# A change to a kernel

A Trainium2 kernel in raw Bass. Each change is traced through the code before it is run; then its result is given, and at the end why.

## The inputs

From the reference program:

~~~python
kernel_name = 'mk_metaformer_d1_conv_nchw256_r2_3c3033'
~~~

The reference program's inputs, by name, type and shape:

~~~text
x: float32 [1, 128, 40, 40]
L0_conv_w_qkv: float32 [384, 128]
L0_conv_b_qkv: float32 [384]
L0_conv_w_proj: float32 [128, 128]
L0_conv_b_proj: float32 [128]
L0_ffn_router_w: float32 [8, 128]
L0_ffn_w1: float32 [8, 128, 128]
L0_ffn_b1: float32 [8, 128]
L0_ffn_w2: float32 [8, 128, 128]
L0_ffn_b2: float32 [8, 128]
~~~

## The kernel

This version passes the check below. Parts that the changes do not touch are left out, as marked.

~~~python
from contextlib import ExitStack
import numpy as np
import concourse.bass as bass
from concourse import mybir
F32 = mybir.dt.float32
I32 = mybir.dt.int32
ALU = mybir.AluOpType
ACT = mybir.ActivationFunctionType
AX = mybir.AxisListType.X
C = 128
HEADS = 8
HC = C // HEADS
SZ = 40
L = SZ * SZ
K = 17
PAD = K // 2
K2 = K * K
PS = SZ + 2 * PAD
# ... lines 19 to 21 left out
NU = 9
# ... lines 23 to 28 left out
Q = 400
NQ = L // Q
NB = 3
NC3 = 3 * C + K
KTW = NU * C + K
GW = 26
YP = SZ + 2 * 8 - 1
NCC = HC - 1
KH = SZ + 8
# ... lines 38 to 42 left out
KIMX = PS * (PS + 1)
NX = SZ + NCC - 1
GX = NX * (PS + 1)
# ... lines 46 to 50 left out
GIMG = (SZ - 1) * PS + SZ + NCC
# ... lines 52 to 56 left out
PN = PL + PW * SZ + 4
NR = 23
E8 = 8
TT = 100
NT = L // TT
# ... lines 62 to 73 stand in the diff
BYPE = 3
NLINK = 17
def lanes():
    s = C - 1 - np.arange(C)
    co = 97 * s % C
    assert ((K2 * co) % C == s).all()
    return s, co, K2 * co // C
def consts():
# ... lines 82 to 95 left out
    d = (p[:, None] + np.arange(TKW)[None]) % K
    t["turn1"] = d == 0
    t["turn2"] = d < 2
    t["ident"] = p[:, None] == np.arange(2 * C)[None] % C
    l = base[:, None] + np.arange(4)[None]
    dy, dx = l // K - PAD, l % K - PAD
# ... lines 102 to 120 left out
    off, at, parts = 0, {}, []
# ... lines 122 to 154 left out
def program(nc, x_in, wq_t, wqr_t, wk_t, wv_t, wp_t, bq_rot, bq_n, bkv, bproj, rw_t, w1, b1_t, w2, b2, ctab, out):
    with ExitStack() as ctx:
# ... lines 157 to 162 left out
        def v(t, off, *dims, parts=C, p0=0):
            pitch = t[:].ap[0][0]
            return bass.AP(t[:].tensor, t[:].offset + p0 * pitch + off, [[pitch, parts]] + [list(d) for d in dims])
# ... lines 166 to 168 left out
        def cv(name, *dims, off=0, parts=C):
            o, n = CAT[name]
            return v(con, o + off, *(dims or [(1, n)]), parts=parts)
        kimg, vimg = sb("kimg", IMGP), sb("vimg", IMGP)
        xt, xln = sb("xt", 3 * NCC * SZ), sb("xln", NCC * XE)
        qrot, sbd = sb("qrot", SZ * YP), sb("sbd", SZ * YP)
        ebs = sb("ebs", L + 2 * NU * C)
        ebd, skb = ebs[:, 0:L], ebs[:, L:L + 2 * NU * C]
        wide = sb("wide", L + NX * SZ)
        frot = wide[:, 0:L]
# ... lines 179 to 192 left out
        slabs = sb("slabs", 2 * NU * C + 2 * KTW + 4 * 8 * KH + 2 * 8 * KH)
        kt = [slabs[:, i * KTW:(i + 1) * KTW] for i in range(2)]
        a0 = 2 * KTW
        sv = [slabs[:, a0 + i * NU * C:a0 + (i + 1) * NU * C] for i in range(2)]
        a0 += 2 * NU * C
        inj, wsplit, wb = [[slabs[:, a0 + (2 * j + i) * 8 * KH:a0 + (2 * j + i + 1) * 8 * KH] for i in range(2)]
                           for j in range(3)]
        scn, exb = sb("scn", 2 * NB * NC3), sb("exb", 2 * NB * NC3)
# ... lines 201 to 205 left out
        prb = sb("prb", 2 * L)
        pr = [prb[:, i * L:(i + 1) * L] for i in range(2)]
        kh = [prb[:, i * KTW:(i + 1) * KTW] for i in range(2)]
        kx = prb[:, 0:KIMX]
        qb.append(sb("qb2", NCC * XE))
        kprod = [xt[:, i * NCC * SZ:(i + 1) * NCC * SZ] for i in range(3)]
        gk = [[v(scn, i * GX0 * (PS + 1), (1, GX0 * (PS + 1))) for i in range(2)],
              [v(sv[0], i * (GX - GX0 * (PS + 1)), (1, GX - GX0 * (PS + 1))) for i in range(2)]]
        wq2, wqr, wk, wv, wp = sb("wq2", 2 * C), sb("wqr", C), sb("wk", C), sb("wv", C), sb("wp", C)
        gv, gv_own = zt, qb[1]
# ... lines 216 to 219 left out
        w1s, w2s = [qb[1][:, i * E8 * C:(i + 1) * E8 * C] for i in range(2)]
        mean_w = sb("mean_w", C)
        epst = sb("epst", 4)
        stat = sb("stat", 2 * NT)
        hb = [v((kimg, vimg)[e // 4], e % 4 * Q, (1, Q)) for e in range(E8)]
# ... lines 225 to 232 stand in the diff
        kimd, vimd = dram("kimd", (C + 2 * HC + 1) * KIMX), dram("vimd", (C + 2 * HC) * IMGP)
        qd = dram("qd", C * L)
        zsl = dram("zsl", (NZK + NZV) * ZBUF + GAP)
        frd = dram("frd", 2 * C * L)
        combd = dram("combd", E8 * L)
        names = """x_in w_q w_kv w_late consts const_set zero_img zero_buf gaps_in
            mean_ready centred sq_ready var_ready std_ready rstd_ready rstd_spread normed
            k_ready v_ready k_copied v_copied qn_ready qn_copied qn_out
            bq_scaled qy_ready qy_copied qr_ready qr_copied
            kx_zero kx_copied kx_out vim_out vim_in dk_ready gv_ready qb_zero kmul kadd
# ... lines 243 to 249 stand in the diff
        zstored = [sem(f"zstored{i}") for i in range(2)]
        zskewed = [sem(f"zskewed{i}") for i in range(2)]
        stored = [sem(f"stored{i}") for i in range(2)]
        skewv = [sem(f"skewv{i}") for i in range(2)]
# ... lines 254 to 256 left out
        nat_in = [sem(f"nat_in{k}") for k in range(NQ)]
# ... lines 258 to 260 left out
        TURNED = []
        for k in range(NQ):
            TURNED.append([])
            for y in range(10 * k, 10 * k + 10):
                if not TURNED[k] or K * y // C != K * TURNED[k][-1][0] // C:
                    TURNED[k].append([y, y])
                TURNED[k][-1][1] = y + 1
# ... lines 268 to 271 left out
        def store_slab(eng, b, src, done):
            eng.dma_start(dv(zsl, zrow(b), (SLAB, C), (1, SLAB)), src[:]).then_inc(done, 16)
# ... lines 274 to 279 left out
        def images_in(eng, d, before, own, done):
            n = 8 * NCC
            eng.dma_start(v(before, 0, (1, GIMG), parts=n),
                          dv(d, (2 * HC + 1) * IMGP + 17 * PS + K + 1 - HC, (IMGP + 1, NCC), (HC * IMGP, 8), (1, GIMG))
                          ).then_inc(done, 16)
            eng.dma_start(v(own, 0, (1, GIMG), parts=n),
                          dv(d, K + 1 - HC, (IMGP + 1, NCC), (HC * IMGP, 8), (1, GIMG))).then_inc(done, 16)
        def edges_in(eng, part):
            a, n = ((0, GX0), (GX0, NX - GX0))[part]
            for dst, row in zip(gk[part], (2 * HC + 1, 0)):
                eng.dma_start(v(dst, 0, (1, n * (PS + 1)), parts=8 * NCC),
                              dv(kimd, row * KIMX + (K + 1 - HC + a) * (PS + 1), (KIMX + PS + 1, NCC), (HC * KIMX, 8),
                                 (1, n * (PS + 1)))).then_inc(gk_in[part], 16)
        def live(cc):
            return 8 * (NCC - cc)
        def vgroup(k, j):
            return sum(VD[:k]) + j
        def vlate(k, j):
            return sum(VGROUPS - n for n in VD[:k]) + j - VD[k]
        def members(j):
# ... lines 300 to 305 stand in the diff
            return CT * PHASES[p][0], CT * len(PHASES[p])
        def rt_(p, i, *dims):
            n = tiles_of(p)[1]
            return v(lg, (0, 300, 600)[p] + i * n * 8, *(dims or [(8, n), (1, 8)]), parts=TT)
# ... lines 310 to 333 left out
        mm = nc.tensor.matmul
# ... lines 335 to 337 left out
        def _(sp):
# ... lines 339 to 360 left out
            def q_load(c, g):
# ... lines 362 to 366 left out
                for cc in range(*GROUPS[g]):
                    n = NCC - cc
                    sp.dma_start(v(qb[c & 1], cc * XE, (1, XE), parts=8 * n),
                                 dv(qd, cc * L + c * XE, (0, n), (HC * L, 8), (1, XE))).then_inc(q_in[c & 1], 16)
            zk_store(0)
            sp.wait_ge(S["kx_copied"], 1)
            sp.dma_start(dv(kimd, 0, (KIMX, C), (1, KIMX)), kx).then_inc(S["kx_out"], 16)
# ... lines 374 to 379 left out
            sp.dma_start(dv(qd, 0, (L, C), (1, L)), qn).then_inc(S["qn_out"], 16)
# ... lines 381 to 416 left out
            for i in range(SZ):
# ... lines 418 to 428 left out
                if i == SZ - 3:
# ... lines 430 to 432 left out
                    images_in(sp, vimd, gv, gv_own, S["vim_in"])
# ... lines 434 to 436 left out
            def turn_out(a, z, done):
                sp.dma_start(dv(frd, a * Q, (L, C), (C * L, 2), (1, (z - a) * Q)),
                             v(wide, a * Q, (0, 2), (1, (z - a) * Q))).then_inc(done, 16)
            def turn_in(k):
                for y0, y1 in TURNED[k]:
                    r0 = K * y0 % C
# ... lines 443 to 453 stand in the diff
            def result(k):
                sp.wait_ge(S["y_evac"], k + 1)
                sp.dma_start(out[:, k * Q:(k + 1) * Q], fin[k]).then_inc(S["out_sent"], 16)
            result(0)
# ... lines 458 to 460 left out
            sp.wait_ge(S["vused_late"], vlate(NQ - 1, VGROUPS - 1) + 1)
            sp.dma_start(v(slabs, 0, (1, E8 * Q)), dv(combd, 0, (0, C), (1, E8 * Q))).then_inc(weights_in, 16)
# ... lines 463 to 466 left out
        def _(pool):
            gp = nc.gpsimd
            gp.memset(pm[0][:], 0.0).then_inc(S["zero_buf"], 1)
            gp.memset(kimg[:], 0.0).then_inc(S["zero_img"], 1)
            gp.memset(vimg[:], 0.0).then_inc(S["zero_img"], 1)
            pool.wait_ge(S["x_in"], 16 * NQ)
            pool.dma_start(con[:], ctab).then_inc(S["consts"], 16)
            gp.memset(pm[1][:], 0.0).then_inc(S["zero_buf"], 1)
            for i in range(2):
                gp.memset(sk[i][:], 0.0).then_inc(S["zero_buf"], 1)
            for i in range(2):
                gp.memset(v(sv[i], SKEW, (1, NU * C - SKEW)), 0.0).then_inc(S["zero_buf"], 1)
                gp.memset(v(kt[i], NU * C, (1, K)), 0.0).then_inc(S["zero_buf"], 1)
# ... lines 480 to 486 stand in the diff
            def spread(x):
                if x >= 2:
                    pool.wait_ge(S["scores_done"], NB * (x - 1))
                for dst, d0, a, n, b in bands(x):
                    gp.tensor_tensor(v((wb, wsplit)[dst][x & 1], TW * (a - d0), (2 * TW, n), (8, 4), (1, 8)),
                                     cv("band", (8, n), (K, 4), (1, 8), off=BOFF - 7 + x + 4 * a - HB * b),
                                     v((qrot, qhalf)[(a + b) & 1], x * YP + 4 * a, (8, n), (1, 4), (1, 8)), ALU.mult
                                     ).then_inc(S["w_ready"], 1)
            def boundary(x):
                pool.wait_ge(S["kadd"], x + 1)
                gp.tensor_tensor(v(inj[x & 1], 0, (8, KH), (1, 8)), cv("hot_of", (0, KH), (1, 8)),
                                 v(sbd, x * YP, (1, KH), (1, 8)), ALU.mult).then_inc(S["inj_ready"], 1)
            def mask(x):
                n = EDGES.index(x)
                if n >= 2:
                    pool.wait_ge(S["masked"], EDGES[n - 2] + 1)
                gp.tensor_tensor(v(mx[n & 1], 0, (SZ, 6), (1, SZ)), cv("rm", (SZ, 6), (1, SZ)),
                                 cv("cm", (SZ, 6), (0, SZ), off=x), ALU.mult).then_inc(S["mask_ready"], 1)
            def boundary_mul(x):
                c, xi = divmod(x, XC)
                pool.wait_ge(q_in[c & 1], 16 * NCC * (c // 2 + 1))
# ... lines 508 to 510 left out
                n = 8 * NCC
                gp.tensor_tensor(v(kprod[x % 3], 0, (1, NCC), (NCC, SZ), parts=n),
                                 v(qb[c & 1], xi * SZ, (XE, NCC), (1, SZ), parts=n),
                                 v(dkx, x * SZ, (SZ, NCC), (1, SZ), parts=n), ALU.mult).then_inc(S["kmul"], 1)
# ... lines 515 to 525 left out
            for i in range(SZ + 2):
# ... lines 527 to 536 left out
                if i == SZ - 1:
                    for j in range(VGROUPS):
                        gp.tensor_tensor(v(qrot, L + j * C, (TW, VGROUPS), (1, TW)),
                                         cv("slot_of", (0, VGROUPS), (1, TW), off=24 - 8 * j),
                                         cv("alive", (VGROUPS, VGROUPS), (0, TW), off=j), ALU.mult
                                         ).then_inc(S["slots_ready"], 1)
                    pool.wait_ge(S["vim_in"], 32)
                    gp.tensor_tensor(v(gv, 0, (1, GIMG), parts=8 * NCC), v(gv, 0, (1, GIMG), parts=8 * NCC),
                                     v(gv_own, 0, (1, GIMG), parts=8 * NCC), ALU.subtract).then_inc(S["gv_ready"], 1)
            def rexp_rows(k):
                if k == 0:
                    pool.wait_ge(S["rden"], 1)
                    pool.wait_ge(S["pt_done"], SZ)
                for g, lo, hi, at in rows_of(k):
                    last = gp.tensor_tensor(v(rexp, at, (SZ, hi - lo), (1, SZ)), v(rt, g, (0, hi - lo), (NB, SZ)),
                                            cv("row_of", (1, hi - lo), (0, SZ), off=lo - (HC * g - 7)), ALU.mult)
                last.then_inc(S["rexp_ready"], 1)
            def late_product(k, j):
                n, m = vlate(k, j), members(j)
                pool.wait_ge(S["eb_out"], k + 1)
                if n == 0:
                    pool.wait_ge(S["av_done"], SZ)
# ... lines 559 to 567 stand in the diff
                gp.tensor_tensor(fin[k], xt[:, k * Q:(k + 1) * Q], xln[:, k * Q:(k + 1) * Q], ALU.add
                                 ).then_inc(S["s_ready"], 1)
            rexp_rows(0)
            rexp_rows(1)
# ... lines 572 to 574 left out
            for k in range(1, NQ):
                for j in range(VD[k], VGROUPS):
# ... lines 577 to 579 left out
        def norm_scalar(act, n0, src, dst, eps):
            for k in range(NQ):
                act.wait_ge(S["centred"], n0 + k + 1)
                nc.scalar.activation(dst[:, k * Q:(k + 1) * Q], src[:, k * Q:(k + 1) * Q], ACT.Square
                                     ).then_inc(S["sq_ready"], 1)
            act.wait_ge(S["var_ready"], n0 // NQ + 1)
            nc.scalar.activation(v(stat, 0, (1, NT), parts=TT), bank(0, (1, NT), parts=TT), ACT.Sqrt,
                                 bias=epst[0:TT, eps:eps + 1]).then_inc(S["std_ready"], 1)
        @block.scalar
        def _(act):
# ... lines 590 to 595 left out
            nc.scalar.activation(stat[0:1, 0:1], epst[0:1, 1:2], ACT.Sqrt)
            norm_scalar(act, 0, tok, pr[0], 0)
            act.wait_ge(S["w_kv"], 48)
            def image(dst, b, ready, copied):
                act.wait_ge(S["zero_img"], b + 1)
                for k in range(NQ):
                    act.wait_ge(S[ready], k + 1)
                    nc.scalar.activation(v(dst, (PAD + 1 + 10 * k) * PS + PAD, (PS, 10), (1, SZ)),
# ... lines 604 to 607 left out
            def zslab(n):
# ... lines 609 to 611 left out
                slab_of(kimg, K * ZORDER[n], uv[n & 1]).then_inc(S["zslab"], 1)
# ... lines 613 to 649 left out
            def exps(x):
                if x >= 2:
                    act.wait_ge(S["pt_done"], x - 1)
                for g in range(NB):
                    act.wait_ge(S["shifted"], NB * x + g + 1)
                    a = g * NC3
                    nc.scalar.activation(v(ex[x & 1], a, (1, NC3)), v(scn, (x & 1) * NB * NC3 + a, (1, NC3)), ACT.Exp,
                                         scale=-1.0, bias=lowest[:, NB * (x & 1) + g:NB * (x & 1) + g + 1],
                                         accum_out=den[:, NB * x + g:NB * x + g + 1]).then_inc(S["exps"], 1)
            def inner_rows(x):
                if inner(x):
                    act.wait_ge(S["pt_done"], x + 1)
                    act.wait_ge(S["av_done"], x - 1)
                    nc.scalar.activation(v(pm[x & 1], PL + HC * PW + 1, (PW, HC), (8, 3), (1, 8)),
                                         bank(3, (8, HC), (512, 3), (1, 8), off=56 + 8 * HC), ACT.Copy
# ... lines 665 to 678 left out
                    half_blocks(i + 2)
            def copy_eb(k):
                act.wait_ge(S["eb_perm"], k + 1)
                nc.scalar.activation(v(scn, 2 * Q + k * Q, (1, Q)), bank(PERMB[k], (1, Q)), ACT.Copy
                                     ).then_inc(S["eb_out"], 1)
# ... lines 684 to 689 stand in the diff
                    act.wait_ge(S["cen_var"], 1)
                nc.scalar.activation(sq[k], bank(CENB[k], (1, Q)), ACT.Square).then_inc(S["cen_sq"], 1)
                nc.scalar.activation(cen[k], bank(CENB[k], (1, Q)), ACT.Copy).then_inc(S["cen_out"], 1)
            def deviation(p):
                t0, n = tiles_of(p)
                act.wait_ge(S["cen_var"], PHASES[p][-1] + 1)
                nc.scalar.activation(v(stat, t0, (1, n), parts=TT), bank(SMALL[p][0], (1, n), off=SMALL[p][1], parts=TT),
                                     ACT.Sqrt, bias=epst[0:TT, 1:2]).then_inc(S["cen_std"], 1)
# ... lines 698 to 701 left out
            def gelu(k, e):
                t = E8 * k + e
                act.wait_ge(S["h_ready"], t + 1)
                if k:
                    act.wait_ge(S["weighted"], t - (E8 - 1))
                nc.scalar.activation(hb[e], bank(up_bank(k, e), (1, Q)), ACT.Gelu, bias=b1s[:, e:e + 1]
                                     ).then_inc(S["gelu_done"], 1)
            def copy_comb(k):
                act.wait_ge(S["comb_t"], k + 1)
                nc.scalar.activation(comb_t(k), bank(COMBB[k], (1, Q), parts=E8), ACT.Copy
                                     ).then_inc(S["comb_copied"], 1)
            nc.scalar.activation(stat[0:1, 0:1], epst[0:1, 1:2], ACT.Sqrt)
            act.wait_ge(S["x_in"], 32 * NQ)
            act.wait_ge(S["w_late"], 80)
# ... lines 716 to 744 stand in the diff
            for e in range(5):
                gelu(1, e)
            second(2)
            for e in range(5, E8):
# ... lines 749 to 754 left out
        def norm_tensor(pe, n0, src, waits, between=lambda: None):
            for k in range(NQ):
                for s_, n in waits(k):
                    pe.wait_ge(s_, n)
                mm(bank(k, (1, Q)), mean_w[:], src[:, k * Q:(k + 1) * Q], start=True, stop=True
                   ).then_inc(S["mean_ready"], 1)
            pe.wait_ge(S["centred"], n0 + NQ)
            for t in range(NT):
                pe.wait_ge(S["sq_ready"], n0 + t * TT // Q + 1)
                last = mm(bank(0, (1, 1), off=t, parts=TT), pr[0][:, t * TT:(t + 1) * TT], mean_w[:, 0:1],
                          start=True, stop=True, skip_group_check=True)
# ... lines 766 to 770 left out
            for t in range(NT):
                last = nc.tensor.transpose(bank(4 + t * TT // Q, (1, TT), off=t * TT % Q), v(stat, NT + t, (0, C), parts=TT),
                                           cv("ident", (1, TT), parts=TT))
# ... lines 774 to 776 left out
        def _(pe):
# ... lines 778 to 780 left out
            for k in range(NQ):
                pe.wait_ge(S["normed"], k + 1)
                mm(bank(k, (1, Q)), wk[:], xln[:, k * Q:(k + 1) * Q], start=True, stop=True).then_inc(S["k_ready"], 1)
            pe.wait_ge(S["w_q"], 80)
            for k in range(NQ):
                mm(bank(4 + k, (1, Q)), wqr[:], xln[:, k * Q:(k + 1) * Q], start=True, stop=True).then_inc(S["qn_ready"], 1)
            for k in range(NQ):
                pe.wait_ge(S["k_copied"], k + 1)
                mm(bank(k, (1, Q)), wv[:], xln[:, k * Q:(k + 1) * Q], start=True, stop=True).then_inc(S["v_ready"], 1)
# ... lines 790 to 846 left out
            def turn_probs(x):
                if x >= 1:
                    pe.wait_ge(S["masked"], x)
                for g in range(NB):
                    pe.wait_ge(S["exps"], NB * x + g + 1)
                    for lw in range(3):
                        nc.tensor.transpose(bank(3 + lw, (8, HC), (7, 8), off=C * g + 7),
                                            v(ex[x & 1], g * NC3 + lw * C, (1, C)), cv("ident", (1, C)))
                for g in range(NB):
                    last = mm(bank(7, (2, HC), (1, 2), off=2 * HC * g + 1, parts=K),
                              v(ex[x & 1], g * NC3 + 3 * C, (1, K)), cv("ident", (8, HC), (1, 2), off=6),
                              start=True, stop=True, skip_group_check=True)
                for g in range(NB):
                    for i in range(NTW):
                        last = mm(bank(7, (64, 2), (1, NR), off=128 + HC * g + 1, parts=TW, p0=TW * i),
                                  v(ex[x & 1], g * NC3 + TW * i, (1, TW)), cv("edge_y", (1, 2 * NR), off=2 * NR * i),
                                  start=(g == 0), stop=(g == NB - 1), skip_group_check=True)
                last.then_inc(S["pt_done"], 1)
            def products(x):
                pe.wait_ge(S["masked"], x + 1)
# ... lines 867 to 870 left out
                for u, i, a, z in parts:
                    at0 = PL + PW * a + 8 * u + TS * i - 1 - a
                    final = not any(q[0] > u and q[1] == i for q in parts)
                    last = mm(bank(6, (1, NPS * (z - a)), off=NPS * a, parts=TW, p0=TW * i),
                              v(sv[x & 1], u * C + TW * i, (1, TW)),
                              v(pm[x & 1], at0, (PW - 1, z - a), (1, NPS)),
                              start=(u == 0), stop=final, skip_group_check=True)
                last.then_inc(S["av_done"], 1)
            def eb_rows(k):
                pe.wait_ge(S["eb_red"], SZ)
                pe.wait_ge(S["shifted"], NB * SZ)
                if k == 3:
                    pe.wait_ge(S["vprod"], vgroup(3, 0))
                for p in range(2):
                    last = mm(bank(PERMB[k], (1, Q)), cv("perm"), v(ebs, p * L + k * Q, (1, Q)), start=(p == 0), stop=(p == 1))
                last.then_inc(S["eb_perm"], 1)
# ... lines 887 to 902 stand in the diff
                late = j >= VD[k]
                if late:
                    n = vlate(k, j)
                    pe.wait_ge(S["vprod_late"], n + 1)
                else:
                    n = vgroup(k, j)
                    pe.wait_ge(S["vprod"], n + 1)
                pe.wait_ge(S["slots_ready"], VGROUPS)
                if j == 0 and k < 2:
                    pe.wait_ge(S["masked"], SZ)
                    pe.wait_ge(S["o_used"], SZ)
# ... lines 914 to 920 stand in the diff
            def x_part(k):
                pe.wait_ge(S["xb_ready"], 1)
                pe.wait_ge(S["late_mats"], 4)
                if k < 3:
                    pe.wait_ge(S["vprod"], (VD[0], VD[0] + VD[1], sum(VD))[k])
                else:
                    pe.wait_ge(S["att_nat"], NQ)
                mm(bank(CENB[k], (1, Q)), mmat[:], xt[:, k * Q:(k + 1) * Q], start=True, stop=False, skip_group_check=True)
            def att_part(k):
                pe.wait_ge(S["att_nat"], k + 1)
                mm(bank(CENB[k], (1, Q)), wpm[:], att[k], start=False, stop=True, skip_group_check=True
                   ).then_inc(S["cen_ready"], 1)
            def variance(k):
                p = min(k, 2)
                pe.wait_ge(S["cen_sq"], k + 1)
# ... lines 936 to 942 stand in the diff
                last.then_inc(S["cen_var"], 1)
            def rstd_rows(k):
                pe.wait_ge(S["cen_rstd"], min(k, 2) + 1)
                pe.wait_ge(S["cen_out"], k + 1)
                for i in range(CT):
                    last = nc.tensor.transpose(bank(CENB[k], (1, TT), off=i * TT), v(stat, NT + CT * k + i, (0, C), parts=TT),
                                               cv("ident", (1, TT), parts=TT))
                last.then_inc(S["rstd_wide"], 1)
            def logits(k):
# ... lines 952 to 954 left out
                for i in range(CT):
                    last = mm(bank(SMALL[p][0], (1, 8), off=SMALL[p][2] + 8 * (CT * k + i - tiles_of(p)[0]), parts=TT),
                              cen[k][:, i * TT:(i + 1) * TT], rw[:], start=True, stop=True, skip_group_check=True)
                last.then_inc(S["logit_ready"], 1)
            def up(k, e):
                t = E8 * k + e
                pe.wait_ge(S["tokens"], k + 1)
                if k == 0 and e == 1:
                    pe.wait_ge(S["rn_out"], NQ)
                if k == 0 and e >= 2:
                    pe.wait_ge(S["gelu_done"], e - 1)
                if k == 1 and e == 0:
                    pe.wait_ge(S["weighted"], E8)
                if t > E8:
                    pe.wait_ge(S["gelu_done"], t - 2)
                mm(bank(up_bank(k, e), (1, Q)), v(w1s, e * C, (1, C)), v(xln, k * Q, (1, Q)),
                   start=True, stop=True).then_inc(S["h_ready"], 1)
            def spread(k, e):
# ... lines 973 to 975 left out
                if t == 0:
                    pe.wait_ge(S["att_nat"], 2)
                elif e == 1 and k < 2:
                    pe.wait_ge(S["comb_copied"], k + 1)
                else:
                    pe.wait_ge(S["weighted"], t - 1)
                for i in range(CT):
                    last = nc.tensor.transpose(bank((6, 4)[e & 1], (1, TT), off=TT * i),
                                               v(lg, comb_at(k) + E8 * i + e, (0, C), parts=TT),
                                               cv("ident", (1, TT), parts=TT))
                last.then_inc(S["c_ready"], 1)
            def comb_rows(k):
                pe.wait_ge(S["route"], NLINK * (min(k, 2) + 1))
                if k == 1:
                    pe.wait_ge(S["weighted"], E8)
                if k >= 2:
                    pe.wait_ge(S["tokens"], k + 1)
                for i in range(CT):
                    last = nc.tensor.transpose(bank(COMBB[k], (1, TT), off=TT * i, parts=E8),
                                               v(lg, comb_at(k) + E8 * i, (1, E8), parts=TT),
                                               cv("ident", (1, TT), parts=TT))
                last.then_inc(S["comb_t"], 1)
# ... lines 998 to 1003 stand in the diff
                pe.wait_ge(S["comb_copied"], k + 1)
                mm(bank(YB, (1, Q)), v(b2s, 0, (1, C), parts=E8), comb_t(k),
                   start=False, stop=False, skip_group_check=True)
            def down(k, e):
                t = E8 * k + e
                pe.wait_ge(S["weighted"], t + 1)
                mm(bank(YB, (1, Q)), v(w2s, e * C, (1, C)), hw[e & 1], start=False, stop=(e == E8 - 1),
                   skip_group_check=True).then_inc(S["y_done"], 1)
            for i in range(SZ + 2):
# ... lines 1013 to 1018 left out
                if 0 <= i - 1 < SZ:
                    turn_probs(i - 1)
                if i == SZ + 1:
                    eb_rows(0)
# ... lines 1023 to 1054 stand in the diff
            spread(0, 1)
            def step(k, e):
                t = E8 * k + e + (3 if k else 2)
                if t < E8 * NQ and (k or t < E8):
                    up(t // E8, t % E8)
                down(k, e)
# ... lines 1061 to 1091 stand in the diff
            spread(1, 0)
            variance(2)
            variance(3)
            y_start(1)
            y_bias(1)
            spread(1, 1)
            step(1, 0)
# ... lines 1099 to 1102 left out
            for e in range(1, E8):
                step(1, e)
# ... lines 1105 to 1107 left out
            for k in range(2, NQ):
# ... lines 1109 to 1114 left out
                for e in range(E8):
                    step(k, e)
        def normalise(dve, n0, k, cen, dst):
            c = slice(k * Q, (k + 1) * Q)
            dve.wait_ge(S["rstd_spread"], n0 + k + 1)
            nc.vector.tensor_tensor(dst[:, c], cen[:, c], bank(4 + k, (1, Q)), ALU.mult).then_inc(S["normed"], 1)
        def norm_vector(dve, n0, src, cen, dst, chunks):
            for k in range(NQ):
                c = slice(k * Q, (k + 1) * Q)
                dve.wait_ge(S["mean_ready"], n0 + k + 1)
                nc.vector.tensor_tensor(cen[:, c], src[:, c], bank(k, (1, Q)), ALU.subtract).then_inc(S["centred"], 1)
# ... lines 1126 to 1130 left out
        def _(dve):
            tt = nc.vector.tensor_tensor
            nc.vector.memset(mean_w[:], 1.0 / C).then_inc(S["const_set"], 1)
            nc.vector.memset(epst[:, 0:1], 1e-6).then_inc(S["const_set"], 1)
            nc.vector.memset(epst[:, 1:2], 1e-5).then_inc(S["const_set"], 1)
# ... lines 1136 to 1139 left out
            nc.vector.tensor_scalar(bqr[:], bqr[:], -HC ** -0.5, None, ALU.mult).then_inc(S["bq_scaled"], 1)
            dve.wait_ge(S["bq_scaled"], 1)
            dve.wait_ge(S["normed"], NQ)
            for k in range(NQ):
                dve.wait_ge(S["qn_ready"], k + 1)
                nc.vector.tensor_scalar(v(qn, 10 * k, (1, 10), (SZ, SZ)), bank(4 + k, (SZ, 10), (1, SZ)), bqn[:, 0:1],
                                        -HC ** -0.5, ALU.add, ALU.mult).then_inc(S["qn_copied"], 1)
            dve.wait_ge(S["k_copied"], NQ)
            dve.wait_ge(S["kx_zero"], 1)
            nc.vector.tensor_copy(v(kx, PAD * (PS + 1) + PAD + 1, (PS + 1, SZ), (1, SZ)),
                                  v(kimg, (PAD + 1) * PS + PAD, (1, SZ), (PS, SZ))).then_inc(S["kx_copied"], 1)
# ... lines 1151 to 1160 left out
            def edge_difference(part):
# ... lines 1162 to 1164 left out
                tt(v(dkx, a * SZ, (SZ, z - a), (1, SZ), parts=n),
                   v(gk[part][0], K, (PS + 1, z - a), (1, SZ), parts=n),
                   v(gk[part][1], 0, (PS + 1, z - a), (1, SZ), parts=n), ALU.subtract).then_inc(S["dk_ready"], 1)
# ... lines 1168 to 1194 left out
            def weigh(x):
# ... lines 1196 to 1205 left out
                tt(v(ebs, x, (L, 2), (SZ, SZ)), bank(7, (64, 2), (1, SZ), off=128 + 8), mask(4 * SZ, (SZ, 2), (1, SZ)),
                   ALU.mult).then_inc(S["eb_red"], 1)
# ... lines 1208 to 1219 left out
                last.then_inc(S["masked"], 1)
            def pick_out(x):
                dve.wait_ge(S["av_done"], x + 1)
                if x >= 1:
                    dve.wait_ge(S["fd_ready"], x)
                tt(osel[:], bank(6, (1, NPS * SZ)), cv("slot_o"), ALU.mult).then_inc(S["o_used"], 1)
            def pick_sum(x):
                dve.wait_ge(S["o_used"], x + 1)
                nc.vector.tensor_reduce(v(frot, x, (SZ, SZ)), v(osel, 0, (NPS, SZ), (1, NPS)), AX, ALU.add
                                        ).then_inc(S["fd_ready"], 1)
# ... lines 1230 to 1232 left out
            dve.wait_ge(q_in[0], 16 * NCC)
            for x in range(2):
                n = 8 * NCC
                tt(v(kprod[x], 0, (1, NCC), (NCC, SZ), parts=n), v(qb[0], x * SZ, (XE, NCC), (1, SZ), parts=n),
                   v(dkx, x * SZ, (SZ, NCC), (1, SZ), parts=n), ALU.mult).then_inc(S["kmul"], 1)
# ... lines 1238 to 1248 left out
            tt(mmat[:], cv("ident", (1, C)), mean_w[:], ALU.subtract).then_inc(S["late_mats"], 1)
            nc.vector.tensor_reduce(epst[:, 2:3], wp[:], AX, ALU.add).then_inc(S["late_mats"], 1)
            dve.wait_ge(S["late_mats"], 2)
            nc.vector.tensor_scalar(epst[:, 3:4], epst[:, 2:3], -1.0 / C, None, ALU.mult).then_inc(S["late_mats"], 1)
            dve.wait_ge(S["late_mats"], 3)
            nc.vector.tensor_scalar(wpm[:], wp[:], epst[:, 3:4], None, ALU.add).then_inc(S["late_mats"], 1)
            def product(k, j):
                n = vgroup(k, j)
# ... lines 1257 to 1267 stand in the diff
                if 0 <= i - 3 < SZ:
                    pick_out(i - 3)
                    pick_sum(i - 3)
                if i < SZ:
# ... lines 1272 to 1277 left out
                if i == SZ:
                    dve.wait_ge(S["exps"], NB * SZ)
                    nc.vector.reciprocal(rt[:], den[:]).then_inc(S["rden"], 1)
                if i + 2 < SZ:
                    boundary_add(i + 2)
            def attend(k):
                dve.wait_ge(S["nat_done"], k + 1)
                dve.wait_ge(S["rn_out"], k + 1)
                tt(att[k], bank(NATB[k], (1, Q)), rn[k], ALU.mult).then_inc(S["att_nat"], 1)
# ... lines 1287 to 1291 left out
            def norm(k):
                dve.wait_ge(S["rstd_wide"], k + 1)
                tt(xln[:, k * Q:(k + 1) * Q], cen[k], bank(CENB[k], (1, Q)), ALU.mult).then_inc(S["tokens"], 1)
# ... lines 1295 to 1301 left out
            def rcol(p, i, wide=False):
                n = tiles_of(p)[1]
                return v(lg, 1400 + 60 * p + i * n, (1, n), *([(0, 8)] if wide else []), parts=TT)
            def route_first(p):
# ... lines 1306 to 1314 left out
                link(nc.vector.scalar_tensor_tensor(rt_(p, 4), rt_(p, 3), -BIG, rt_(p, 1), ALU.mult, ALU.add))
                link(red(rcol(p, 2), rt_(p, 4), ALU.max))
                link(tt(rt_(p, 7, (1, n)), rcol(p, 2), v(stat, NT + t0, (1, n), parts=TT), ALU.mult))
            def route_rest(p):
                n = tiles_of(p)[1]
                iota = cv("iota", (0, n), (1, 8), parts=TT)
                link(tt(rt_(p, 2), rt_(p, 4), rcol(p, 2, True), ALU.is_ge))
                link(tt(rt_(p, 5), rt_(p, 2), iota, ALU.mult))
                link(red(rcol(p, 3), rt_(p, 5), ALU.min))
                link(tt(rt_(p, 6), iota, rcol(p, 3, True), ALU.is_equal))
                dve.wait_ge(S["second"], p + 1)
                link(nc.vector.tensor_scalar(rcol(p, 4), rt_(p, 8, (1, n)), 0.5, 0.5, ALU.mult, ALU.add))
                link(nc.vector.tensor_scalar(rcol(p, 5), rt_(p, 8, (1, n)), -0.5, 0.5, ALU.mult, ALU.add))
                link(tt(rt_(p, 3), rt_(p, 3), rcol(p, 4, True), ALU.mult))
                link(tt(rt_(p, 6), rt_(p, 6), rcol(p, 5, True), ALU.mult))
                link(tt(rt_(p, 0), rt_(p, 3), rt_(p, 6), ALU.add), last=True)
                assert count[0] == NLINK * (p + 1)
            def weighted(k, e):
                t = E8 * k + e
                dve.wait_ge(S["gelu_done"], t + 1)
                if k < BYPE:
                    dve.wait_ge(S["c_ready"], t + 1)
                elif e == 0:
                    dve.wait_ge(weights_in, 16)
                if t >= 2:
                    dve.wait_ge(S["y_done"], t - 1)
                tt(hw[e & 1], hb[e], bank((6, 4)[e & 1], (1, Q)) if k < BYPE else weight_slab(k, e), ALU.mult
                   ).then_inc(S["weighted"], 1)
            def finish(k):
                dve.wait_ge(S["y_done"], E8 * (k + 1))
                dve.wait_ge(S["s_ready"], k + 1)
                tt(fin[k], fin[k], bank(YB, (1, Q)), ALU.add).then_inc(S["y_evac"], 1)
            product(0, 1)
            product(0, 2)
            product(1, 0)
# ... lines 1350 to 1378 stand in the diff
            rstd(2)
            weighted(1, 0)
            norm(2)
            weighted(1, 1)
            norm(3)
            weighted(1, 2)
            route_first(2)
            weighted(1, 3)
            route_rest(2)
            for e in range(4, E8):
                weighted(1, e)
            finish(1)
            for k in range(2, NQ):
                for e in range(E8):
                    weighted(k, e)
                finish(k)
def kernel(x, L0_conv_w_qkv, L0_conv_b_qkv, L0_conv_w_proj, L0_conv_b_proj,
# ... lines 1396 to 1401 left out
    rot = (p[:, None] - K * np.arange(SZ)[None]) % C
    rev = HC * (7 - p // HC) + p % HC
    t = np.ascontiguousarray
    arrays = {
        "x_in": t(x.reshape(C, L)),
# ... lines 1407 to 1423 left out
~~~

## The check

Each version is built for the chip and then run in the instruction-level simulator with its race detector on. The run must end, and the outputs must be finite and agree with the reference within bounds. A version can fail by a data race, a semaphore race, a deadlock, NaN or inf, wrong values, a read of memory that it has not written, or a refusal by the build. The simulator fills memory that was never written with NaN and refuses most reads of bytes that still belong to an earlier tile.

## Change 1, to the kernel above

~~~diff
--- before.py
+++ after.py
@@ -62,12 +62,13 @@
 CT = Q // TT
 PHASES = ((0,), (1,), (2, 3))
 VGROUPS = 4
-VD = (3, 3, 3, 3)
-VQ = 8 * NCC
+VD = (3, 2, 2, 2)
 NATB = (7, 6, 7, 7)
 PERMB = (0, 1, 2, 2)
 CENB = (0, 1, 2, 7)
-RNB = (4, 5, 4, 5)
+RNB = (4, 5, 3, 5)
+TURNB = 3
+NPR = 4
 SMALL = ((4, 0, 32), (1, 416, 424), (2, 400, 408))
 COMBB = (4, 4, 2, 7)
 YB = 3
@@ -225,8 +226,7 @@
         hw = [v(scn, i * Q, (1, Q)) for i in range(2)]
         mmat, wpm = wk, wv
         cen = [uv[k // 2][:, k % 2 * Q:(k % 2 + 1) * Q] for k in range(NQ)]
-        sq = [v(slabs, 4 * L, (1, Q)), v(slabs, 4 * L, (1, Q)), pr[0][:, 0:Q], pr[0][:, Q:2 * Q]]
-        eb_late = [v(scn, 2 * Q + k * Q, (SZ, 10), (1, SZ), parts=VQ) for k in range(NQ)]
+        sq = [v(slabs, 4 * L, (1, Q)), v(slabs, 4 * L, (1, Q)), v(sbd, L, (1, Q)), v(wide, 2 * L, (1, Q))]
         ps = ctx.enter_context(nc.psum_tensor("ps", [C, 8 * 512], F32))
         def bank(b, *dims, off=0, parts=C, p0=0):
             return v(ps, 512 * b + off, *dims, parts=parts, p0=p0)
@@ -243,7 +243,7 @@
             zslab zt_ready zt_copied
             qhalf_in slab_copied w_ready inj_ready kt_half kt_turned scores_done shifted exps pt_done mask_ready masked inner_out
             kh_zero kh_copied eb_red av_done o_used fd_ready
-            late_mats slots_ready rot_first rot_out nat_done eb_perm eb_out vprod vprod_late vused vused_late rden rexp_ready r_nat rn_out att_nat
+            late_mats slots_ready turn_ready turn_copied rot_out nat_done eb_perm eb_out vprod vprod_late vused vused_late rden rexp_ready r_nat rn_out att_nat
             xb_ready cen_ready cen_sq cen_out cen_var cen_std cen_rstd rstd_wide tokens logit_ready route second
             comb_t comb_copied h_ready comb_out c_ready gelu_done weighted y_done y_evac s_ready out_sent""".split()
         S = {n: sem(n) for n in names}
@@ -300,6 +300,9 @@
             return len(range(j, NCC, VGROUPS))
         def late_buf(n):
             return L * (n & 1)
+        def product_buf(n, *dims, off=0, parts=C):
+            b = n % NPR
+            return v(prb if b < 2 else slabs, L * b + off, *dims, parts=parts)
         def weight_slab(k, e):
             return v(slabs, e * Q, (1, Q))
         def tiles_of(p):
@@ -443,11 +446,8 @@
                     sp.dma_start(v(sbd, y0 * SZ, (SZ, y1 - y0), (1, SZ)),
                                  dv(frd, r0 * L + y0 * SZ, (L, C), (K * L + SZ, y1 - y0), (1, SZ))).then_inc(nat_in[k], 16)
             sp.wait_ge(S["fd_ready"], SZ)
-            turn_out(0, 1, S["rot_first"])
             turn_out(1, NQ, S["rot_out"])
             sp.wait_ge(S["inj_ready"], SZ)
-            sp.wait_ge(S["rot_first"], 16)
-            turn_in(0)
             sp.wait_ge(S["rot_out"], 16)
             for k in range(1, NQ):
                 turn_in(k)
@@ -480,7 +480,7 @@
             gp.memset(qrot[:], 0.0).then_inc(S["zero_buf"], 1)
             gp.memset(sbd[:], 0.0).then_inc(S["zero_buf"], 1)
             pool.wait_ge(S["var_ready"], 1)
-            gp.memset(prb[:], 0.0).then_inc(S["kx_zero"], 1)
+            gp.memset(kx, 0.0).then_inc(S["kx_zero"], 1)
             pool.wait_ge(S["qy_ready"], NQ)
             for i in range(2):
                 gp.memset(qb[i][:], 0.0).then_inc(S["qb_zero"], 1)
@@ -559,9 +559,9 @@
                     pool.wait_ge(S["gv_ready"], 1)
                 if n >= 2:
                     pool.wait_ge(S["vused_late"], n - 1)
-                src = v(scn, 2 * Q + k * Q, (0, m), (SZ, 10), (1, SZ), parts=VQ)
-                gp.tensor_tensor(v(slabs, late_buf(n), (Q, m), (SZ, 10), (1, SZ), parts=VQ), src,
-                                 v(gv, j + 10 * k * PS, (VGROUPS, m), (PS, 10), (1, SZ), parts=VQ), ALU.mult
+                src = v(scn, 2 * Q + k * Q, (0, m), (SZ, 10), (1, SZ), parts=C)
+                gp.tensor_tensor(v(slabs, late_buf(n), (Q, m), (SZ, 10), (1, SZ), parts=C), src,
+                                 v(gv, j + 10 * k * PS, (VGROUPS, m), (PS, 10), (1, SZ), parts=C), ALU.mult
                                  ).then_inc(S["vprod_late"], 1)
             def start_sum(k):
                 pool.wait_ge(S["tokens"], k + 1)
@@ -684,6 +684,9 @@
             def copy_rn(k):
                 act.wait_ge(S["r_nat"], k + 1)
                 nc.scalar.activation(rn[k], bank(RNB[k], (1, Q)), ACT.Copy).then_inc(S["rn_out"], 1)
+            def copy_turn():
+                act.wait_ge(S["turn_ready"], 1)
+                nc.scalar.activation(v(sbd, 0, (1, Q)), bank(TURNB, (1, Q)), ACT.Copy).then_inc(S["turn_copied"], 1)
             def centred(k):
                 act.wait_ge(S["cen_ready"], k + 1)
                 if k == 1:
@@ -716,29 +719,31 @@
             nc.scalar.activation(xt[:, 0:L], xt[:, 0:L], ACT.Identity, bias=bp[:, 0:1]).then_inc(S["xb_ready"], 1)
             copy_eb(0)
             copy_eb(1)
+            copy_eb(2)
+            copy_turn()
             copy_rn(0)
-            copy_eb(2)
             copy_rn(1)
+            centred(0)
+            deviation(0)
+            nc.scalar.activation(epst[0:1, 2:3], epst[0:1, 1:2], ACT.Gelu)
             copy_rn(2)
-            centred(0)
             copy_rn(3)
-            deviation(0)
             act.wait_ge(S["w_late"], 112)
             gelu(0, 0)
             gelu(0, 1)
             second(0)
+            centred(1)
+            copy_eb(3)
             copy_comb(0)
             gelu(0, 2)
-            centred(1)
+            deviation(1)
             gelu(0, 3)
-            deviation(1)
             gelu(0, 4)
             gelu(0, 5)
-            copy_eb(3)
+            centred(2)
             gelu(0, 6)
             second(1)
             gelu(0, 7)
-            centred(2)
             centred(3)
             copy_comb(1)
             deviation(2)
@@ -887,16 +892,28 @@
             def rn_rows(k):
                 pe.wait_ge(S["masked"], SZ)
                 pe.wait_ge(S["rexp_ready"], k + 1)
-                if k >= 2:
-                    pe.wait_ge(S["rn_out"], k - 1)
+                if k == 2:
+                    pe.wait_ge(S["turn_copied"], 1)
+                if k == 3:
+                    pe.wait_ge(S["rn_out"], 2)
                 todo = rows_of(k)
                 for n, (g, lo, hi, at) in enumerate(todo):
                     last = mm(bank(RNB[k], (1, SZ * (hi - lo)), off=SZ * (lo - 10 * k)), cv("head_of"),
                               v(rexp, at, (1, SZ * (hi - lo))), start=(n == 0), stop=(n == len(todo) - 1),
                               skip_group_check=True)
                 last.then_inc(S["r_nat"], 1)
+            def turn_first():
+                pe.wait_ge(S["masked"], SZ)
+                pe.wait_ge(S["fd_ready"], SZ)
+                for y in range(10):
+                    last = mm(bank(TURNB, (1, SZ), off=SZ * y), cv("ident", (1, C), off=K * y % C), v(frot, y * SZ, (1, SZ)),
+                              start=True, stop=True, skip_group_check=True)
+                last.then_inc(S["turn_ready"], 1)
             def turned_back(k):
-                pe.wait_ge(nat_in[k], 16 * len(TURNED[k]))
+                if k == 0:
+                    pe.wait_ge(S["turn_copied"], 1)
+                else:
+                    pe.wait_ge(nat_in[k], 16 * len(TURNED[k]))
                 mm(bank(NATB[k], (1, Q)), cv("perm"), v(sbd, k * Q, (1, Q)), start=False, stop=True, skip_group_check=True
                    ).then_inc(S["nat_done"], 1)
             def vsum(k, j):
@@ -914,7 +931,7 @@
                 elif j == 0:
                     pe.wait_ge(S["att_nat"], (1, 3)[k - 2])
                 for m in range(members(j)):
-                    src = v(slabs, late_buf(n) + m * Q, (1, Q)) if late else v(pr[n & 1], m * Q, (1, Q))
+                    src = v(slabs, late_buf(n) + m * Q, (1, Q)) if late else product_buf(n, (1, Q), off=m * Q)
                     last = mm(bank(NATB[k], (1, Q), parts=TW, p0=TW * m), slots[j][:, TW * m:TW * (m + 1)], src,
                               start=(j == 0), stop=False, skip_group_check=True)
                 last.then_inc(S["vused_late" if late else "vused"], 1)
@@ -936,7 +953,7 @@
                 if k:
                     pe.wait_ge(S["cen_out"], k + 1)
                 else:
-                    pe.wait_ge(S["rn_out"], 3)
+                    pe.wait_ge(S["rn_out"], 1)
                 for i in range(CT):
                     last = mm(bank(SMALL[p][0], (1, 1), off=SMALL[p][1] + CT * k + i - tiles_of(p)[0], parts=TT),
                               sq[k][:, i * TT:(i + 1) * TT], mean_w[:, 0:1], start=True, stop=True, skip_group_check=True)
@@ -998,6 +1015,8 @@
             def y_start(k):
                 if k:
                     pe.wait_ge(S["y_evac"], k)
+                else:
+                    pe.wait_ge(S["rn_out"], 3)
                 pe.wait_ge(S["att_nat"], k + 1)
                 mm(bank(YB, (1, Q)), wp[:], att[k], start=True, stop=False, skip_group_check=True)
             def y_bias(k):
@@ -1023,32 +1042,36 @@
                 if 0 <= i - 2 < SZ:
                     products(i - 2)
             eb_rows(1)
+            vsum(0, 0)
             eb_rows(2)
+            turn_first()
+            vsum(0, 1)
             rn_rows(0)
             rn_rows(1)
-            vsum(0, 0)
-            vsum(0, 1)
             vsum(0, 2)
             vsum(0, 3)
             turned_back(0)
             x_part(0)
-            rn_rows(2)
             vsum(1, 0)
             att_part(0)
             vsum(1, 1)
+            variance(0)
+            rn_rows(2)
             rn_rows(3)
-            variance(0)
-            vsum(1, 2)
             rstd_rows(0)
             logits(0)
+            vsum(1, 2)
             vsum(1, 3)
             turned_back(1)
             pe.wait_ge(S["w_late"], 16 * 7)
             up(0, 0)
             up(0, 1)
-            vsum(2, 0)
             x_part(1)
             y_start(0)
+            vsum(2, 0)
+            att_part(1)
+            vsum(2, 1)
+            eb_rows(3)
             spread(0, 0)
             comb_rows(0)
             y_bias(0)
@@ -1061,31 +1084,28 @@
                 if k < BYPE and e + 2 < E8:
                     spread(k, e + 2)
             step(0, 0)
-            att_part(1)
-            vsum(2, 1)
-            step(0, 1)
             variance(1)
             vsum(2, 2)
-            step(0, 2)
+            step(0, 1)
+            vsum(2, 3)
+            turned_back(2)
             logits(1)
             rstd_rows(1)
-            vsum(2, 3)
-            turned_back(2)
+            step(0, 2)
+            vsum(3, 0)
             step(0, 3)
-            eb_rows(3)
+            vsum(3, 1)
+            x_part(2)
+            att_part(2)
             step(0, 4)
-            vsum(3, 0)
-            vsum(3, 1)
+            vsum(3, 2)
             step(0, 5)
-            vsum(3, 2)
             vsum(3, 3)
             turned_back(3)
             step(0, 6)
-            x_part(2)
-            att_part(2)
-            step(0, 7)
             x_part(3)
             att_part(3)
+            step(0, 7)
             for e in range(3):
                 up(1, e)
             comb_rows(1)
@@ -1257,11 +1277,11 @@
                 dve.wait_ge(S["eb_out"], k + 1)
                 if n == 0:
                     dve.wait_ge(S["gv_ready"], 1)
-                if n >= 2:
-                    dve.wait_ge(S["vused"], n - 1)
-                tt(v(pr[n & 1], 0, (Q, VGROUPS), (SZ, 10), (1, SZ), parts=VQ),
-                   bank(PERMB[k], (0, VGROUPS), (SZ, 10), (1, SZ), parts=VQ),
-                   v(gv, j + 10 * k * PS, (VGROUPS, VGROUPS), (PS, 10), (1, SZ), parts=VQ), ALU.mult).then_inc(S["vprod"], 1)
+                if n >= NPR:
+                    dve.wait_ge(S["vused"], n - NPR + 1)
+                tt(product_buf(n, (Q, VGROUPS), (SZ, 10), (1, SZ), parts=C),
+                   bank(PERMB[k], (0, VGROUPS), (SZ, 10), (1, SZ), parts=C),
+                   v(gv, j + 10 * k * PS, (VGROUPS, VGROUPS), (PS, 10), (1, SZ), parts=C), ALU.mult).then_inc(S["vprod"], 1)
             for i in range(SZ + 3):
                 if i == SZ + 2:
                     product(0, 0)
@@ -1350,29 +1370,26 @@
             attend(0)
             product(1, 1)
             rstd(0)
-            product(1, 2)
             norm(0)
             route_first(0)
+            product(2, 0)
             attend(1)
             route_rest(0)
-            product(2, 0)
+            product(2, 1)
             weighted(0, 0)
-            product(2, 1)
             weighted(0, 1)
-            product(2, 2)
             rstd(1)
             weighted(0, 2)
             norm(1)
+            attend(2)
+            product(3, 0)
             weighted(0, 3)
-            attend(2)
+            product(3, 1)
+            weighted(0, 4)
             route_first(1)
-            weighted(0, 4)
-            product(3, 0)
+            weighted(0, 5)
             route_rest(1)
-            weighted(0, 5)
-            product(3, 1)
             weighted(0, 6)
-            product(3, 2)
             attend(3)
             weighted(0, 7)
             finish(0)
~~~

### Trace

1. Hunks in order.
- Constants: VD (3,3,3,3) to (3,2,2,2); VQ removed; RNB to (4,5,3,5); TURNB = 3; NPR = 4.
- `sq[2]`, `sq[3]` move from `pr[0]` to `sbd` at L and `wide` at 2L; `eb_late` goes.
- Semaphore `rot_first` is dropped; `turn_ready`, `turn_copied` are added.
- `product_buf`: four buffers, prb 0 and 1600, slabs 3200 and 4800.
- SP: the first quarter no longer goes through `frd`.
- Pool: memset of `kx` instead of `prb`; `late_product` on 128 partitions.
- ACT: `copy_turn`, a Gelu on `epst[0:1, 2:3]`, reordered copies.
- PE: `rn_rows` waits, `turn_first`, `turned_back(0)`, `vsum` source, `variance(0)` and `y_start(0)` waits, new order.
- DVE: `product` on 128 partitions with a four-deep wait, new order.

2. Counts. `vgroup` gives k0: 0,1,2; k1: 3,4; k2: 5,6; k3: 7,8 (9 early groups). `vlate` gives (0,3)=0, (1,2)=1, (1,3)=2, (2,2)=3, (2,3)=4, (3,2)=5, (3,3)=6 (7 late groups). SP waits `vlate(NQ - 1, VGROUPS - 1) + 1` = 7, which matches. Early j is at most 2, where `members(j)` is 4, so a product's VGROUPS blocks are all real members. The DVE list issues exactly (0,0..2), (1,0..1), (2,0..1), (3,0..1).

3. Buffer space. `slabs` holds 2304 + 2338 + 2304 = 6946 columns. Late buffers and weights use 0..3200, product buffers 3200..6400, `sq[0/1]` 6400..6800: disjoint and inside. `sbd` has 40*55 = 2200, so L+Q = 2000 fits. `wide` has 1600 + 54*40 = 3760, so 3600 fits.

4. Can product(0,2) overwrite `sv[1]` or `inj` still in use? It writes slabs 3200..4800 after `pick_out(39)`, which waits `av_done` 40; PE's `products(39)` is the last `sv` reader, and PE completes its matmuls in order. Product(1,0) at 4800..6400 covers score operands read earlier on PE. Both are ordered.

5. Reuse: `dve.wait_ge(S["vused"], n - NPR + 1)`. n=4 waits 1 (group 0 consumed), n=5 waits 2, n=8 waits 5. Correct, since `vused` rises in group order on PE.

6. Partitions 120..127. `product` now reads `gv` (= `zt`) there, while `images_in` and the subtraction fill only 120. Is that NaN? These rows hold `zt`'s earlier contents, and the lines that size and fill `zt` are left out. The columns reach 14 + 39*56 + 39 = 2237. The old `vsum` already multiplied 128 rows, including stale key data in late slabs, so the slot weights there must be zero. `zt` was a working buffer filled under `zt_copied`; nothing printed shows rows missing. This stays a residual risk.

7. Memset: `kx` is prb 0..3192 of 3200. The last 8 columns are read only as part of buffer 1, written whole (4*400) by product n=1. Rows 120..127 of both prb buffers are now written too. Closed.

8. `turn_first`. Output row m for image row y is `frot[(17y + m) % 128]`; the DMA gave `frd[r0 + p + 17(y-y0)]` on doubled rows, the same. Largest offset is y=7: 119, and 119+128 = 247 lies inside the 256 columns of ident. Ten blocks of 40 fill 400 columns of bank 3. Each `start=True` clears only bits, and nothing accumulates. `turn_in(1..3)` reads columns from 400 on, all written by `turn_out(1, NQ)`.

9. Does `copy_turn` write `sbd` 0..400 while Pool's `boundary` still reads it? It waits `turn_ready`, set by PE after `masked` 40. PE's scores consume every `inj` before that, so Pool's reads are behind it. `turned_back(0)` waits `turn_copied` before its read.

10. Banks. Bank 3: probabilities released by `masked` SZ, then turn, then rn(2) after `turn_copied`, then y after `rn_out` 3. Bank 4: rn(0), then variance(0) after `rn_out` 1. Bank 5: rn(1), then rn(3) after `rn_out` 2; up(0,1) waits 4. Bank 2: `eb_rows(3)` waits `vprod` 7, so product(2,1) has read it; `x_part(2)` waits 9. Bank 7: vsum(2,0) waits `att_nat` 1, vsum(3,0) waits 3, x_part(3) waits 4. All closed.

11. Gelu warm-up writes `epst[0:1, 2:3]`, which DVE wrote and read for `late_mats`. ACT is past `cen_ready` 1, and PE's `x_part(0)` waited `late_mats` 4. Ordered; later Sqrt uses only column 1.

12. Deadlock walk. PE vsum(0,0) needs product(0,0), then pick_out(39): both ahead on DVE. turned_back(0) needs copy_turn after copy_eb(2), and `eb_rows(2)` is earlier on PE. variance(0) frees deviation(0), then rn(2), rn(3). vsum(2,1) needs product(2,1) after `route_rest(0)`, which needs `second(0)` after gelu(0,0), gelu(0,1); their ups are earlier. centred(1) needs att_part(1), before vsum(2,1). copy_eb(3) then copy_comb(0) follow PE's order.

13. Later: `rstd_rows(1)` needs deviation(1) after gelu(0,2), whose up is in step(0,0). vsum(3,0) needs product(3,0): `eb_out` 4, `vused` 4, both met. step(0,3) needs weighted(0,3), right after it on DVE. centred(2) needs att_part(2), before step(0,4). weighted(0,6) needs `second(1)` after gelu(0,6), up in step(0,4). attend(3) needs turned_back(3), before step(0,6). No cycle.

14. Bank 1 at `logits(1)`. Formerly step(0,2) stood before it and waited weighted(0,2), which DVE issues after rstd(1), so deviation(1)'s read of bank 1 was over. Now step(0,1) is the last step before it, and weighted(0,1) precedes rstd(1). Can logits(1) write bank 1 during deviation(1)'s read? The Trainium skill calls two engines in one bank and quadrant a collision. The waits in `logits` are left out, so no race is shown.

15. New `sq[2]`, `sq[3]`: `sbd` past L was last read by `boundary`, and the visible loop users of `wide` are finished by `cen_ready` 3. Other tenants of these regions are in unprinted lines.

16. Weighing: counts, buffers, banks and queue order agree. The riskiest new access is the product write into live `slabs`, closed by `dve.wait_ge(S["av_done"], x + 1)` at x = 39. What remains is the unseen logits wait (a race) and `zt` rows 120..127 (NaN). A pass is the forecast.

Verdict before the run: it passes the check (chance of passing: 69 in 100).

### Result

The version passed the check.

## Why change 1 passed

A near version read memory that it had not written, or went out of bounds:

~~~text
RuntimeError: Attempt to read data for sbuf tensor slabs (id: 20) accessed memory that's partially uninitialized
~~~

From that version to this one:

~~~diff
--- before.py
+++ after.py
@@ -64,5 +64,4 @@
 VGROUPS = 4
 VD = (3, 2, 2, 2)
-VQ = 8 * NCC
 NATB = (7, 6, 7, 7)
 PERMB = (0, 1, 2, 2)
@@ -229,5 +228,4 @@
         cen = [uv[k // 2][:, k % 2 * Q:(k % 2 + 1) * Q] for k in range(NQ)]
         sq = [v(slabs, 4 * L, (1, Q)), v(slabs, 4 * L, (1, Q)), v(sbd, L, (1, Q)), v(wide, 2 * L, (1, Q))]
-        eb_late = [v(scn, 2 * Q + k * Q, (SZ, 10), (1, SZ), parts=VQ) for k in range(NQ)]
         ps = ctx.enter_context(nc.psum_tensor("ps", [C, 8 * 512], F32))
         def bank(b, *dims, off=0, parts=C, p0=0):
@@ -483,5 +481,5 @@
             gp.memset(sbd[:], 0.0).then_inc(S["zero_buf"], 1)
             pool.wait_ge(S["var_ready"], 1)
-            gp.memset(prb[:], 0.0).then_inc(S["kx_zero"], 1)
+            gp.memset(kx, 0.0).then_inc(S["kx_zero"], 1)
             pool.wait_ge(S["qy_ready"], NQ)
             for i in range(2):
@@ -562,7 +560,7 @@
                 if n >= 2:
                     pool.wait_ge(S["vused_late"], n - 1)
-                src = v(scn, 2 * Q + k * Q, (0, m), (SZ, 10), (1, SZ), parts=VQ)
-                gp.tensor_tensor(v(slabs, late_buf(n), (Q, m), (SZ, 10), (1, SZ), parts=VQ), src,
-                                 v(gv, j + 10 * k * PS, (VGROUPS, m), (PS, 10), (1, SZ), parts=VQ), ALU.mult
+                src = v(scn, 2 * Q + k * Q, (0, m), (SZ, 10), (1, SZ), parts=C)
+                gp.tensor_tensor(v(slabs, late_buf(n), (Q, m), (SZ, 10), (1, SZ), parts=C), src,
+                                 v(gv, j + 10 * k * PS, (VGROUPS, m), (PS, 10), (1, SZ), parts=C), ALU.mult
                                  ).then_inc(S["vprod_late"], 1)
             def start_sum(k):
@@ -1282,7 +1280,7 @@
                 if n >= NPR:
                     dve.wait_ge(S["vused"], n - NPR + 1)
-                tt(product_buf(n, (Q, VGROUPS), (SZ, 10), (1, SZ), parts=VQ),
-                   bank(PERMB[k], (0, VGROUPS), (SZ, 10), (1, SZ), parts=VQ),
-                   v(gv, j + 10 * k * PS, (VGROUPS, VGROUPS), (PS, 10), (1, SZ), parts=VQ), ALU.mult).then_inc(S["vprod"], 1)
+                tt(product_buf(n, (Q, VGROUPS), (SZ, 10), (1, SZ), parts=C),
+                   bank(PERMB[k], (0, VGROUPS), (SZ, 10), (1, SZ), parts=C),
+                   v(gv, j + 10 * k * PS, (VGROUPS, VGROUPS), (PS, 10), (1, SZ), parts=C), ALU.mult).then_inc(S["vprod"], 1)
             for i in range(SZ + 3):
                 if i == SZ + 2:
~~~

The weak place is rows 120 to 127 of the product buffers. `vsum` reads `product_buf(n, (1, Q), off=m * Q)` on all 128 partitions, while the old `VQ = 8 * NCC` is 120. In the passing kernel the early products lay in `pr`, inside `prb`, and `gp.memset(prb[:], 0.0)` had filled those eight rows. Late buffers stayed in `slabs` columns 0 to 3200, over the `kt` and `sv[0]` regions.

The change puts groups with `n % NPR` of 2 or 3 at `slabs` 3200 to 6400. These columns overlap the end of `sv[0]`, `sv[1]`, `inj`, `wsplit` and the start of `wb`, and no printed line clears all of them.

With `parts=VQ` the near version left rows 120 to 127 of those blocks to whatever earlier code had written, and the run refused a `slabs` read as partially uninitialized. The message names no instruction or column; the reader is likely `vsum`, probably in the 4800 to 6400 buffer. Now `tt(product_buf(n, (Q, VGROUPS), (SZ, 10), (1, SZ), parts=C)` writes every row and all 1600 columns first, so the smaller `kx` memset is enough too.

The deciding rule comes from the check and message: every byte that a matmul such as those in `vsum` reads must have been written. It holds even if the slot weights on those rows are zero.

The trace in hindsight. The forecast was right. Recounted, 9 early and 7 late groups, 6946 columns in `slabs`, and waits of 1, 2 and 5 for n = 4, 5 and 8 all agree with the code.

Steps 6 and 7 came nearest: they took up rows 120 to 127 of `gv` and of `prb`. Neither said that the same rows of the new `slabs` buffers need the 128-partition write, and step 16 named overwriting of live `slabs` as the riskiest access instead.

Steps 6, 14 and 15 rested on left-out lines: the filling of `zt`, the waits in `logits`, other tenants of `sbd` and `wide`. The pass settles these three doubts for the simulator only; the chip is not run.

To carry over. When a buffer that is written on 120 partitions and read on 128 moves out of memory that a memset had cleared, check who writes the remaining eight rows at the new address before the first read.
